# A change to a kernel

A Trainium2 kernel in Tile for eight cores. Each change is traced through the code before it is run; then its result is given, and at the end why.

## The inputs

From the reference program:

~~~python
kernel_name = 'mk_decoder_postln_d1_seqx_r8_10f5de'
~~~

The reference program's inputs, by name, type and shape, before any split over the cores:

~~~text
x: bfloat16 [16, 128, 128]
ctx_1024: bfloat16 [16, 77, 128]
L0_attn_W1: bfloat16 [128, 128]
L0_attn_W2: bfloat16 [128, 128]
L0_attn_W3: bfloat16 [128, 128]
L0_attn_Wo: bfloat16 [128, 128]
L0_xattn_Wq: bfloat16 [128, 128]
L0_ffn_gate_w: bfloat16 [128, 8]
L0_ffn_w1s: bfloat16 [8, 128, 512]
L0_ffn_w2s: bfloat16 [8, 512, 128]
L0_ffn_w3s: bfloat16 [8, 128, 512]
~~~

## The kernel

This version passes the check below.

~~~python
import math
import numpy as np
import ml_dtypes
import concourse.bass as bass
import concourse.tile as tile
from concourse import mybir
from concourse.replica_groups import get_cc_xor_peer_info
BF = mybir.dt.bfloat16
F32 = mybir.dt.float32
HF = mybir.dt.float16
U32 = mybir.dt.uint32
ACTF = mybir.ActivationFunctionType
ALU = mybir.AluOpType
AX = mybir.AxisListType
POOL = mybir.EngineType.Pool
PE = mybir.EngineType.PE
ACT = mybir.EngineType.Activation
DVE = mybir.EngineType.DVE
NB = 2
S = 128
D = 128
LK = 77
NE = 8
EPS = 1e-5
C_PM, C_MK, C_BM, C_I16, C_IO = 0, 128, 206, 214, 230
C_N = 238
def input_shard_spec():
    cores = ("core_a", "core_b", "hbm")
    return {"x": (cores, None, None), "ctx_1024": (cores, None, None)}
def _consts():
    t = np.zeros((128, C_N), np.float32)
    for c in range(8):
        for r in range(16):
            t[8 * r + c, C_PM + 16 * c + r] = 1.0
        t[16 * c:16 * c + 16, C_BM + c] = 1.0
    for p in range(128):
        t[p, C_I16 + p % 16] = 1.0
    t[:, C_IO:C_IO + 8] = np.arange(8)
    q = np.arange(128)[:, None]
    k = np.arange(LK)[None, :]
    t[:, C_MK:C_MK + LK] = np.where(k <= q, 0.0, -1e30)
    rope = np.zeros((128, 256), np.float32)
    inv = 1.0 / 10000.0 ** (np.arange(0, 16, 2, dtype=np.float32) / 16)
    pos = np.arange(128, dtype=np.float32)
    fr = np.repeat(pos[:, None] * inv[None, :], 2, axis=-1)
    cos, sin = np.cos(fr), np.sin(fr)
    order = np.array([8 * r + c for c in range(8) for r in range(16)])
    cosT, sinT = cos[order].T, sin[order].T
    for g in range(2):
        for blk in range(4):
            rows = slice(64 * g + 16 * blk, 64 * g + 16 * blk + 16)
            rope[rows, 0:128] = cosT if blk < 2 else sinT
            rope[rows, 128:256] = cosT if blk % 2 == 0 else sinT
    return t, rope
def kernel(tc: tile.TileContext, ins: dict, outs: list) -> None:
    nc = tc.nc
    out = outs[0]
    tab, rope = _consts()
    cdram = nc.inline_tensor(tab.astype(ml_dtypes.bfloat16), name="ktab")
    rdram = nc.inline_tensor(rope.astype(np.float16), name="krope")
    recv = nc.dram_tensor("recv", [NB, 8, 128, D], BF)
    import contextlib
    with contextlib.ExitStack() as st:
        sb = st.enter_context(tc.sbuf_pool(name="sb", bufs=1))
        wk = st.enter_context(tc.sbuf_pool(name="wk", bufs=3))
        pp = st.enter_context(tc.tile_pool(name="ps", bufs=1, space=bass.MemoryType.PSUM))
        tiles = _loads(tc, nc, ins, sb, cdram, rdram, recv)
        cc = st.enter_context(tc.collective(replica_groups=[list(range(8))], shared_outs=[recv[:]], sems=NB))
        with tc.manual_schedule(engines={PE, ACT, DVE, POOL}):
            mine = _compute(tc, nc, ins, sb, wk, pp, tiles)
        for b in range(NB):
            nc.scalar.dma_start(out=out[b], in_=mine[:, b])
        ndma = 4
        for arm in tc.SwitchCoreId(engines=[POOL], n=128):
            rank = arm.logical % 8
            if rank == 0:
                cc.wait_entry_barrier(synchronizes=[recv[:]])
                for b in range(NB):
                    cc.wait_inc(cc.sems[b], 7 * ndma, acquire=[recv[b]])
            else:
                peer = get_cc_xor_peer_info(arm.logical, rank)
                bits = [i for i in range(16) if peer.peer_dma_mask >> i & 1]
                k = (rank * ndma) % len(bits)
                use = (bits + bits)[k:k + ndma]
                mask = sum(1 << i for i in use)
                for b in range(NB):
                    cc.remote_dma(recv[b, rank], mine[:, b], remote_sem=cc.sems[b],
                                  pid=peer.peer_pid, routing_id=peer.peer_routing_id, dma_engine_mask=mask)
        orr = out.rearrange("(r b) (q s) h -> b r q (s h)", b=NB, q=16)
        for b in range(NB):
            nc.sync.dma_start(out=orr[b][1:8], in_=recv[b, 1:8].rearrange("r (q s) h -> r q (s h)", q=16))
def _loads(tc, nc, ins, sb, cdram, rdram, recv):
    def T(name, shape, dt):
        return sb.tile(shape, dt, name=name)
    xs = T("xs", [128, NB, D], BF)
    ct = T("ct", [128, C_N], BF)
    rt = T("rt", [128, 256], HF)
    w1, w2, w3, wo, wq = (T(n, [128, 128], BF) for n in ("w1", "w2", "w3", "wo", "wq"))
    cx = T("cx", [LK, NB, D], BF)
    gw = T("gw", [128, NE], BF)
    fw1 = T("fw1", [128, NE, 512], BF)
    fw3 = T("fw3", [128, NE, 512], BF)
    fw2 = T("fw2", [128, NE, 4, 128], BF)
    ident = T("ident", [128, 128], BF)
    R = T("R", [128, 8, 2, 16], BF)
    nm = [T(f"nm{b}", [128, 2, 64], BF) for b in range(NB)]
    vaug = [T(f"vaug{b}", [128, 8, 32], HF) for b in range(NB)]
    epst = T("epst", [128, 1], F32)
    half = T("half", [128, 1], F32)
    nc.sync.dma_start(out=w1[:], in_=ins["L0_attn_W1"][:, :])
    nc.scalar.dma_start(out=w2[:], in_=ins["L0_attn_W2"][:, :])
    nc.sync.dma_start(out=xs[:], in_=ins["x"].rearrange("b s e -> s b e"))
    nc.scalar.preload_act_table_set("natural_log_exp_and_others")
    nc.scalar.dma_start(out=w3[:], in_=ins["L0_attn_W3"][:, :])
    nc.sync.dma_start(out=rt[:], in_=rdram[:])
    nc.scalar.dma_start(out=ct[:], in_=cdram[:])
    nc.sync.dma_start(out=cx[:], in_=ins["ctx_1024"].rearrange("b s e -> s b e"))
    zero = T("zero", [128, 256], BF)
    nc.vector.memset(zero[:], 0.0)
    for b in range(NB):
        nc.sync.dma_start(out=recv[b, 1:8].rearrange("r (q s) h -> (r q) (s h)", q=64)[:, 0:256].rearrange("(j p) f -> p j f", p=64),
                          in_=zero[0:64].unsqueeze(1).to_broadcast([64, 7, 256]))
    return xs, ct, rt, w1, w2, w3, wo, wq, cx, gw, fw1, fw3, fw2, ident, R, nm, vaug, epst, half
def _compute(tc, nc, ins, sb, wk, pp, tiles):
    mm = nc.tensor.matmul
    V, A, G_ = nc.vector, nc.scalar, nc.gpsimd
    def ps(name, shape, bank, dt=F32):
        return pp.tile(shape, dt, name=name, offset=bank * 2048)
    def T(name, shape, dt):
        return sb.tile(shape, dt, name=name)
    (xs, ct, rt, w1, w2, w3, wo, wq, cx, gw, fw1, fw3, fw2, ident, R, nm, vaug, epst, half) = tiles
    w1r = ins["L0_ffn_w1s"].rearrange("e h i -> h e i")
    w3r = ins["L0_ffn_w3s"].rearrange("e h i -> h e i")
    w2r = ins["L0_ffn_w2s"].rearrange("e (p j) h -> p e j h", j=4)
    G_.memset(ident[:], 0.0)
    G_.affine_select(out=ident[:], in_=ident[:], compare_op=ALU.not_equal, fill=1.0, base=0,
                     pattern=[[-1, 128]], channel_multiplier=1)
    G_.dma_start(out=wq[:], in_=ins["L0_xattn_Wq"][:, :])
    G_.dma_start(out=wo[:], in_=ins["L0_attn_Wo"][:, :])
    G_.dma_start(out=gw[:], in_=ins["L0_ffn_gate_w"][:, :])
    for lo in (0, 4):
        nc.sync.dma_start(out=fw1[:, lo:lo + 4], in_=w1r[:, lo:lo + 4])
        nc.sync.dma_start(out=fw3[:, lo:lo + 4], in_=w3r[:, lo:lo + 4])
        nc.sync.dma_start(out=fw2[:, lo:lo + 4], in_=w2r[:, lo:lo + 4])
    V.memset(epst[:], EPS)
    V.memset(half[:], -0.5)
    for b in range(NB):
        V.memset(nm[b][:], 0.0)
        V.memset(vaug[b][:], 1.0)
    idv = ident[:].rearrange("p (c d two) -> p c d two", c=8, two=2)
    R1 = R[:, :, 1].rearrange("p c (d two) -> p c d two", two=2)
    V.tensor_copy(R[:, :, 0], ident[:].rearrange("p (c d) -> p c d", c=8))
    V.tensor_scalar(R1[:, :, :, 0], idv[:, :, :, 1], -1.0, None, ALU.mult)
    V.tensor_copy(R1[:, :, :, 1], idv[:, :, :, 0])
    wcq_p = ps("wcq_p", [128, 8, 2, 2, 16], 7)
    wck_p = ps("wck_p", [128, 8, 2, 32], 0)
    for t in range(2):
        mm(wcq_p[:, :, t], lhsT=w1[:], rhs=R[:, :, t].unsqueeze(2).to_broadcast([128, 8, 2, 16]),
           start=True, stop=True)
    mm(wck_p[:], lhsT=w2[:], rhs=R[:].rearrange("p c t d -> p c (t d)").unsqueeze(2).to_broadcast([128, 8, 2, 32]),
       start=True, stop=True)
    xT_p = ps("xT_p", [128, 4, 128], 6)
    for b in range(NB):
        mm(xT_p[:, b], lhsT=xs[:, b], rhs=ident[:], start=True, stop=True)
    mm(xT_p[:, 2], lhsT=w3[:], rhs=ident[:], start=True, stop=True)
    wc = T("wc", [128, 2, 8, 64], BF)
    xT = T("xT", [128, NB, 128], BF)
    w3T = T("w3T", [128, 128], BF)
    A.copy(wc[:, 0].rearrange("p c m -> p (c m)"), wcq_p[:].rearrange("p c t u d -> p (c t u d)"))
    V.tensor_copy(wc[:, 1].rearrange("p c m -> p (c m)"), wck_p[:].rearrange("p c u m -> p (c u m)"))
    A.copy(xT[:], xT_p[:, 0:2])
    A.copy(w3T[:], xT_p[:, 2])
    qk = [ps(f"qk{b}", [128, 2, 4, 8, 16], 2 + 2 * b) for b in range(NB)]
    def proj(b, w):
        for c in range(8):
            for g in range(2):
                mm(qk[b][64 * g:64 * g + 64, w, :, c, :], lhsT=wc[:, w, c], rhs=xT[:, b, 64 * g:64 * g + 64],
                   start=(c == 0), stop=(c == 7), skip_group_check=True)
    for w in range(2):
        proj(0, w)
    vt_p = ps("vt_p", [128, 512], 7)
    mm(vt_p[:, 0:256], lhsT=w3T[:], rhs=xT[:].rearrange("p b s -> p (b s)"), start=True, stop=True)
    for w in range(2):
        proj(1, w)
    wst = T("wst", [128, 6], F32)
    wmv = T("wmv", [128, 2], F32)
    wqc = T("wqc", [128, 128], HF)
    V.bn_stats(wst[:], wq[:])
    V.bn_aggr(wmv[:], wst[:])
    V.tensor_scalar(wqc[:], wq[:], wmv[:, 0:1], None, ALU.subtract)
    prep = ps("prep", [128, 3, 128], 6)
    mm(prep[:, 0], lhsT=wo[:], rhs=ident[:], start=True, stop=True)
    mm(prep[:, 1], lhsT=wq[:], rhs=ident[:], start=True, stop=True)
    mm(prep[:, 2], lhsT=wq[:], rhs=wqc[:], start=True, stop=True)
    ctx_p = vt_p[:, 256:256 + NB * LK].rearrange("p (b k) -> p b k", b=NB)
    for b in range(NB):
        mm(ctx_p[:, b], lhsT=cx[:, b], rhs=ident[0:LK, 0:LK], start=True, stop=True)
    tq = rt[:, 0:128].unsqueeze(1).to_broadcast([128, 4, 128])
    tk = rt[:, 128:256].unsqueeze(1).to_broadcast([128, 4, 128])
    qs = [T(f"q{b}", [128, 4, 128], HF) for b in range(NB)]
    ks = [T(f"k{b}", [128, 4, 128], HF) for b in range(NB)]
    raw = [[T(f"raw{b}{w}", [128, 4, 128], HF) for w in range(2)] for b in range(NB)]
    flat = lambda b, w: qk[b][:, w].rearrange("p i c r -> p i (c r)")
    vt = T("vt", [128, NB, 8, 16], HF)
    V.tensor_tensor(qs[0][:], flat(0, 0), tq, ALU.mult)
    A.copy(raw[0][1][:], flat(0, 1))
    V.tensor_tensor(ks[0][:], raw[0][1][:], tk, ALU.mult)
    A.copy(vt[:].rearrange("p b h r -> p (b h r)"), vt_p[:, 0:256])
    for w in range(2):
        A.copy(raw[1][w][:], flat(1, w))
    vexp = [T(f"vexp{b}", [128, 8, 8, 16], HF) for b in range(NB)]
    for b in range(NB):
        G_.tensor_tensor(
            vexp[b][:], vt[:, b].unsqueeze(2).to_broadcast([128, 8, 8, 16]),
            ct[:, C_BM:C_BM + 8].unsqueeze(1).unsqueeze(3).to_broadcast([128, 8, 8, 16]), ALU.mult)
    s_p = [ps(f"s{b}", [128, 2, 4, 128], 2 * b) for b in range(NB)]
    def scores(b):
        for i in range(4):
            for g in range(2):
                sl = slice(64 * g, 64 * g + 64)
                mm(s_p[b][:, g, i], lhsT=qs[b][sl, i], rhs=ks[b][sl, i], start=True, stop=True)
    def rmax(b, g):
        V.tensor_reduce(nm[b][:, g, 0:4], s_p[b][:, g], axis=AX.X, op=ALU.max, negate=True)
    wT = T("wT", [128, 2, 128], BF)
    Gs = T("Gs", [128, 128], HF)
    ctxT = T("ctxT", [128, NB, LK], BF)
    GC = T("GC", [128, NB, LK], HF)
    vx = T("vx", [LK, NB, D], HF)
    wop = T("wop", [128, 128], BF)
    A.copy(ctxT[:], ctx_p)
    A.copy(wT[:], prep[:, 0:2])
    A.mul(Gs[:], prep[:, 2], 1.0 / math.sqrt(D))
    scores(0)
    V.tensor_tensor(qs[1][:], raw[1][0][:], tq, ALU.mult)
    rmax(0, 0)
    V.tensor_tensor(ks[1][:], raw[1][1][:], tk, ALU.mult)
    rmax(0, 1)
    t_p = [ps(f"t{b}", [128, 2, 4, 128], 4 if b == 0 else 0) for b in range(NB)]
    pb = [None, None]
    nt = [T(f"nt{b}", [128, 128], BF) for b in range(NB)]
    E = [T(f"e{b}", [128, 2, 4, 128], HF) for b in range(NB)]
    def scoresT(b):
        for i in range(4):
            for g in range(2):
                sl = slice(64 * g, 64 * g + 64)
                mm(t_p[b][:, g, i], lhsT=ks[b][sl, i], rhs=qs[b][sl, i], start=(i == 0), stop=False,
                   skip_group_check=True)
    def nmT(b, g):
        sl = slice(64 * g, 64 * g + 64)
        mm(pb[b][sl, 0:128], lhsT=nm[b][:, g], rhs=ident[:], start=True, stop=True)
        A.copy(nt[b][sl], pb[b][sl, 0:128])
    def addmax(b, g):
        sl = slice(64 * g, 64 * g + 64)
        for i in range(4):
            sel = ident[sl, 64 * g + i:64 * g + i + 1].to_broadcast([64, 128])
            mm(t_p[b][:, g, i], lhsT=sel, rhs=nt[b][sl, :], start=False, stop=True, skip_group_check=True)
        A.activation(E[b][:, g], t_p[b][:, g], ACTF.Exp, scale=1.0 / math.sqrt(8.0))
    def vmm(b):
        for h in range(8):
            mm(pb[b][:, 128 + 16 * h:144 + 16 * h], lhsT=vexp[b][:, h].rearrange("p c r -> p (c r)"),
               rhs=ct[:, C_I16:C_I16 + 16], start=True, stop=True)
        A.copy(vaug[b][:, :, 0:16], pb[b][:, 128:256].rearrange("p (h d) -> p h d", h=8))
    pb[0] = ps("pb0", [128, 512], 6)
    scores(1)
    scoresT(0)
    nmT(0, 0)
    gc_p = vt_p[:, 0:NB * LK].rearrange("p (b k) -> p b k", b=NB)
    mm(gc_p, lhsT=Gs[:], rhs=ctxT[:], start=True, stop=True)
    mm(vt_p[:, 256:384], lhsT=ct[:, C_PM:C_PM + 128], rhs=wT[:, 0], start=True, stop=True)
    addmax(0, 0)
    A.copy(GC[:], gc_p)
    A.copy(wop[:], vt_p[:, 256:384])
    nmT(0, 1)
    rmax(1, 0)
    rmax(1, 1)
    addmax(0, 1)
    vmm(0)
    for b in range(NB):
        mm(vt_p[0:LK, 128 * b:128 * b + 128], lhsT=ctxT[:, b], rhs=wT[:, 1], start=True, stop=True)
    A.copy(vx[:], vt_p[0:LK, 0:256].rearrange("p (b d) -> p b d", b=NB))
    pb[1] = ps("pb1", [128, 512], 7)
    scoresT(1)
    for g in range(2):
        nmT(1, g)
    pa = [ps(f"pa{b}", [128, 512], 2 + b) for b in range(NB)]
    x2b = [T(f"x2b{b}", [128, 128], HF) for b in range(NB)]
    x2T = T("x2T", [128, NB, 128], HF)
    comb = [T(f"cm{b}", [128, NE], F32) for b in range(NB)]
    def chain(b):
        o_p = pb[b][:, 256:512].rearrange("p (h d) -> p h d", h=8)
        tl = lambda n, shape, dt: T(f"{n}{b}", shape, dt)
        z, zT_p = pa[b][:, 0:128], pa[b][:, 128:256]
        sc = pb[b][:, 0:LK]
        for h in range(8):
            mm(o_p[:, h, 0:17], lhsT=E[b][:, h // 4, h % 4], rhs=vaug[b][:, h, 0:17], start=True, stop=True)
        mm(z, lhsT=ident[:], rhs=xs[:, b], start=True, stop=False, skip_group_check=True)
        mm(zT_p, lhsT=xs[:, b], rhs=ident[:], start=False, stop=False, skip_group_check=True)
        mm(sc, lhsT=ident[:], rhs=ct[:, C_MK:C_MK + LK], start=True, stop=False)
        yield
        ri = tl("ri", [128, 8], F32)
        o2 = tl("o2", [128, 128], HF)
        V.reciprocal(ri[:], o_p[:, :, 16])
        V.tensor_tensor(o2[:].rearrange("p (h d) -> p h d", h=8), o_p[:, :, 0:16],
                        ri[:].unsqueeze(2).to_broadcast([128, 8, 16]), ALU.mult)
        yield
        zT = tl("zT", [128, 128], HF)
        mm(zT_p, lhsT=o2[:], rhs=wop[:], start=False, stop=True, skip_group_check=True)
        mm(z, lhsT=wop[:], rhs=o2[:], start=False, stop=True, skip_group_check=True)
        A.copy(zT[:], zT_p)
        s6, mv, lg, rs = (tl("sa", [128, 6], F32), tl("ma", [128, 2], F32), tl("la", [128, 1], F32),
                          tl("ra", [128, 1], F32))
        V.bn_stats(s6[:], z)
        V.bn_aggr(mv[:], s6[:])
        yield
        mm(sc, lhsT=zT[:], rhs=GC[:, b], start=False, stop=True)
        A.activation(lg[:], mv[:, 1:2], ACTF.Ln, bias=epst[:, 0:1])
        A.activation(rs[:], lg[:], ACTF.Exp, scale=-0.5)
        yield
        mx = tl("mx", [128, 1], F32)
        nx = tl("nx", [128, 1], F32)
        V.tensor_reduce(mx[:], sc, axis=AX.X, op=ALU.max, negate=True)
        V.tensor_tensor(nx[:], mx[:], rs[:], ALU.mult)
        yield
        pr = tl("pr", [128, LK], HF)
        sumx = tl("sumx", [128, 1], F32)
        A.activation(pr[:], sc, ACTF.Exp, bias=nx[:, 0:1], scale=rs[:, 0:1], accum_out=sumx[:, 0:1])
        x1 = tl("x1", [128, 128], F32)
        V.tensor_scalar(x1[:], z, mv[:, 0:1], rs[:, 0:1], ALU.subtract, ALU.mult)
        yield
        rx = tl("rx", [128, 1], F32)
        pt_p = pb[b][0:LK, 128:256]
        pT = tl("pT", [LK, 128], HF)
        mm(pt_p, lhsT=pr[:], rhs=ident[:], start=True, stop=True)
        V.reciprocal(rx[:], sumx[:])
        A.copy(pT[:], pt_p)
        yield
        pv = pa[b][:, 256:384]
        t2 = tl("t2", [128, 128], F32)
        mm(pv, lhsT=pT[:], rhs=vx[:, b], start=True, stop=True)
        V.scalar_tensor_tensor(t2[:], pv, rx[:, 0:1], x1[:], ALU.mult, ALU.add)
        yield
        s6, mv, lg, rs = (tl("sb", [128, 6], F32), tl("mb", [128, 2], F32), tl("lb", [128, 1], F32),
                          tl("rb", [128, 1], F32))
        V.bn_stats(s6[:], t2[:])
        V.bn_aggr(mv[:], s6[:])
        yield
        A.activation(lg[:], mv[:, 1:2], ACTF.Ln, bias=epst[:, 0:1])
        A.activation(rs[:], lg[:], ACTF.Exp, scale=-0.5)
        yield
        V.tensor_scalar(x2b[b][:], t2[:], mv[:, 0:1], rs[:, 0:1], ALU.subtract, ALU.mult)
        yield
        x2_p = pb[b][:, 256:384]
        mm(x2_p, lhsT=x2b[b][:], rhs=ident[:], start=True, stop=True)
        yield
        if b == NB - 1:
            A.preload_act_table_set("silu_and_others")
        A.copy(x2T[:, b], x2_p)
        yield
    c0, c1 = chain(0), chain(1)
    next(c0)
    next(c0)
    addmax(1, 0)
    next(c0)
    addmax(1, 1)
    vmm(1)
    next(c1)
    done = object()
    live = [c0, c1]
    while live:
        for c in list(live):
            if next(c, done) is done:
                live.remove(c)
    def router(b):
        lg_p = pb[b][:, 384:392]
        mm(lg_p, lhsT=x2T[:, b], rhs=gw[:], start=True, stop=True)
        tl = lambda n, shape, dt=F32: T(f"{n}{b}", shape, dt)
        lg, m8, i8, i8f = tl("lgt", [128, NE]), tl("m8", [128, 8]), tl("i8", [128, 8], U32), tl("i8f", [128, 8])
        dd, th, p1, ca, cb = tl("dd", [128, 1]), tl("th", [128, 1]), tl("p1", [128, 2]), tl("ca", [128, NE]), tl("cb", [128, NE])
        io8 = tl("io8", [128, NE])
        G_.tensor_copy(io8[:], ct[:, C_IO:C_IO + 8])
        V.tensor_copy(lg[:], lg_p)
        V.max(m8[:], lg[:])
        V.max_index(i8[:], m8[:], lg[:])
        G_.tensor_tensor(dd[:], m8[:, 0:1], m8[:, 1:2], ALU.subtract)
        A.activation(th[:], dd[:], ACTF.Tanh, scale=0.5)
        G_.tensor_copy(i8f[:], i8[:])
        G_.tensor_scalar(p1[:, 0:1], th[:], 0.5, 0.5, ALU.mult, ALU.add)
        G_.tensor_scalar(p1[:, 1:2], th[:], -0.5, 0.5, ALU.mult, ALU.add)
        G_.tensor_scalar(ca[:], io8[:], i8f[:, 0:1], p1[:, 0:1], ALU.is_equal, ALU.mult)
        G_.tensor_scalar(cb[:], io8[:], i8f[:, 1:2], p1[:, 1:2], ALU.is_equal, ALU.mult)
        G_.tensor_tensor(comb[b][:], ca[:], cb[:], ALU.add)
    mine = T("mine", [128, NB, D], BF)
    acc = [x2b[b][:] for b in range(NB)]
    units = ([(0, (0,)), (1, (0,)), (0, (1,)), (1, (1,))] + [(e, (0, 1)) for e in range(2, 6)]
             + [(6, (0,)), (7, (0,)), (6, (1,)), (7, (1,))])
    n = 0
    def first(e, bs):
        nonlocal n
        nb = len(bs)
        rhs = x2T[:, bs[0]:bs[0] + nb].rearrange("p b s -> p (b s)")
        per = 4 // nb
        its = []
        for c0 in range(0, 4, per):
            h1 = ps(f"h1_{n}", [128, per, 128 * nb], n % 2)
            h3 = ps(f"h3_{n}", [128, per, 128 * nb], 4 + n % 2)
            n += 1
            for j in range(per):
                mm(h1[:, j], lhsT=fw1[:, e, c0 + j::4], rhs=rhs, start=True, stop=True)
            for j in range(per):
                mm(h3[:, j], lhsT=fw3[:, e, c0 + j::4], rhs=rhs, start=True, stop=True)
            sl = wk.tile([128, per, 128 * nb], BF, name="sl")
            it = wk.tile([128, per, 128 * nb], BF, name="it")
            A.activation(sl[:], h1[:], ACTF.Silu)
            V.tensor_tensor(it[:], h3[:], sl[:], ALU.mult)
            its.append(it)
            yield its, per
    def second(e, bs, its, per, y_p, part):
        nb = len(bs)
        for k in range(nb):
            for j in range(per):
                mm(y_p[:, k], lhsT=its[part][:, j, 128 * k:128 * k + 128], rhs=fw2[:, e, part * per + j],
                   start=(part == 0 and k == 0 and j == 0), stop=(part == 4 // per - 1 and j == per - 1),
                   skip_group_check=True)
    def evac(u, e, bs, y_p):
        tail = e == 7 or (e == 6 and bs == (1,))
        if tail:
            for k, b in enumerate(bs):
                a = wk.tile([128, 128], F32, name=f"acc{b}")
                V.scalar_tensor_tensor(a[:], y_p[:, k], comb[b][:, e:e + 1], acc[b], ALU.mult, ALU.add)
                acc[b] = a[:]
            return
        for k, b in enumerate(bs):
            ysc = wk.tile([128, 128], F32, name=f"ysc{b}")
            a = wk.tile([128, 128], F32, name=f"acc{b}")
            A.activation(ysc[:], y_p[:, k], ACTF.Identity, scale=comb[b][:, e:e + 1])
            G_.tensor_tensor(a[:], acc[b], ysc[:], ALU.add)
            acc[b] = a[:]
    def ln3_stats(b):
        s6, mv, ve, rs = (T(f"sc{b}", [128, 6], F32), T(f"mc{b}", [128, 2], F32), T(f"vc{b}", [128, 1], F32),
                          T(f"rc{b}", [128, 1], F32))
        V.bn_stats(s6[:], acc[b])
        V.bn_aggr(mv[:], s6[:])
        if b == 0:
            G_.tensor_scalar(ve[:], mv[:, 1:2], EPS, 1.0, ALU.add, ALU.mult)
            G_.tensor_tensor(rs[:], ve[:], half[:], ALU.pow)
        else:
            A.activation(ve[:], mv[:, 1:2], ACTF.Ln, bias=epst[:, 0:1])
            A.activation(rs[:], ve[:], ACTF.Exp, scale=-0.5)
        return mv, rs
    def ln3_norm(b, mv, rs):
        V.tensor_scalar(mine[:, b], acc[b], mv[:, 0:1], rs[:, 0:1], ALU.subtract, ALU.mult)
    router(0)
    pend = []
    stats0 = None
    for u, (e, bs) in enumerate(units):
        y_p = ps(f"y{u}", [128, len(bs), 128], 2 + u % 2)
        part = 0
        for its, per in first(e, bs):
            pend.append((u, e, bs, list(its), per, y_p, part))
            part += 1
            if len(pend) > 1:
                u_, e_, bs_, its_, per_, y_, part_ = pend.pop(0)
                second(e_, bs_, its_, per_, y_, part_)
                if part_ == 4 // per_ - 1:
                    evac(u_, e_, bs_, y_)
                    if (e_, bs_) == (7, (0,)):
                        stats0 = ln3_stats(0)
        if u == 1:
            router(1)
    A.preload_act_table_set("natural_log_exp_and_others")
    u_, e_, bs_, its_, per_, y_, part_ = pend.pop(0)
    ln3_norm(0, *stats0)
    second(e_, bs_, its_, per_, y_, part_)
    evac(u_, e_, bs_, y_)
    ln3_norm(1, *ln3_stats(1))
    return mine
~~~

## The check

Each version is built for the chip and then run in the instruction-level simulator with its race detector on. The run must end, and the outputs must be finite and agree with the reference within bounds. A version can fail by a data race, a semaphore race, a deadlock, NaN or inf, wrong values, a read of memory that it has not written, or a refusal by the build. The simulator fills memory that was never written with NaN and refuses most reads of bytes that still belong to an earlier tile. Tile gives a tile its slot at its first write; tiles of one tag take their slots in the order in which the code first writes them, while other ready work may be reordered; a deadlock over slots is found when the kernel is built.

## Change 1, to the kernel above

~~~diff
--- before.py
+++ after.py
@@ -64,10 +64,8 @@
         sb = st.enter_context(tc.sbuf_pool(name="sb", bufs=1))
         wk = st.enter_context(tc.sbuf_pool(name="wk", bufs=3))
         pp = st.enter_context(tc.tile_pool(name="ps", bufs=1, space=bass.MemoryType.PSUM))
-        tiles = _loads(tc, nc, ins, sb, cdram, rdram, recv)
-        cc = st.enter_context(tc.collective(replica_groups=[list(range(8))], shared_outs=[recv[:]], sems=NB))
         with tc.manual_schedule(engines={PE, ACT, DVE, POOL}):
-            mine = _compute(tc, nc, ins, sb, wk, pp, tiles)
+            cc, mine = _compute(tc, nc, st, ins, sb, wk, pp, cdram, rdram, recv)
         for b in range(NB):
             nc.scalar.dma_start(out=out[b], in_=mine[:, b])
         ndma = 4
@@ -89,7 +87,11 @@
         orr = out.rearrange("(r b) (q s) h -> b r q (s h)", b=NB, q=16)
         for b in range(NB):
             nc.sync.dma_start(out=orr[b][1:8], in_=recv[b, 1:8].rearrange("r (q s) h -> r q (s h)", q=16))
-def _loads(tc, nc, ins, sb, cdram, rdram, recv):
+def _compute(tc, nc, st, ins, sb, wk, pp, cdram, rdram, recv):
+    mm = nc.tensor.matmul
+    V, A, G_ = nc.vector, nc.scalar, nc.gpsimd
+    def ps(name, shape, bank, dt=F32):
+        return pp.tile(shape, dt, name=name, offset=bank * 2048)
     def T(name, shape, dt):
         return sb.tile(shape, dt, name=name)
     xs = T("xs", [128, NB, D], BF)
@@ -102,213 +104,233 @@
     fw3 = T("fw3", [128, NE, 512], BF)
     fw2 = T("fw2", [128, NE, 4, 128], BF)
     ident = T("ident", [128, 128], BF)
+    cen = T("cen", [128, 128], BF)
     R = T("R", [128, 8, 2, 16], BF)
     nm = [T(f"nm{b}", [128, 2, 64], BF) for b in range(NB)]
     vaug = [T(f"vaug{b}", [128, 8, 32], HF) for b in range(NB)]
     epst = T("epst", [128, 1], F32)
     half = T("half", [128, 1], F32)
+    zero = T("zero", [64, 256], BF)
+    io8 = T("io8", [128, NE], F32)
+    G_.memset(ident[:], 0.0)
+    G_.affine_select(out=ident[:], in_=ident[:], compare_op=ALU.not_equal, fill=1.0, base=0,
+                     pattern=[[-1, 128]], channel_multiplier=1)
     nc.sync.dma_start(out=w1[:], in_=ins["L0_attn_W1"][:, :])
-    nc.scalar.dma_start(out=w2[:], in_=ins["L0_attn_W2"][:, :])
-    nc.sync.dma_start(out=xs[:], in_=ins["x"].rearrange("b s e -> s b e"))
-    nc.scalar.preload_act_table_set("natural_log_exp_and_others")
-    nc.scalar.dma_start(out=w3[:], in_=ins["L0_attn_W3"][:, :])
+    A.dma_start(out=xs[:], in_=ins["x"].rearrange("b s e -> s b e"))
+    nc.sync.dma_start(out=w2[:], in_=ins["L0_attn_W2"][:, :])
+    G_.dma_start(out=wq[:], in_=ins["L0_xattn_Wq"][:, :])
+    A.preload_act_table_set("natural_log_exp_and_others")
+    A.dma_start(out=w3[:], in_=ins["L0_attn_W3"][:, :])
+    G_.dma_start(out=wo[:], in_=ins["L0_attn_Wo"][:, :])
     nc.sync.dma_start(out=rt[:], in_=rdram[:])
-    nc.scalar.dma_start(out=ct[:], in_=cdram[:])
+    A.dma_start(out=ct[:], in_=cdram[:])
     nc.sync.dma_start(out=cx[:], in_=ins["ctx_1024"].rearrange("b s e -> s b e"))
-    zero = T("zero", [128, 256], BF)
-    nc.vector.memset(zero[:], 0.0)
-    for b in range(NB):
-        nc.sync.dma_start(out=recv[b, 1:8].rearrange("r (q s) h -> (r q) (s h)", q=64)[:, 0:256].rearrange("(j p) f -> p j f", p=64),
-                          in_=zero[0:64].unsqueeze(1).to_broadcast([64, 7, 256]))
-    return xs, ct, rt, w1, w2, w3, wo, wq, cx, gw, fw1, fw3, fw2, ident, R, nm, vaug, epst, half
-def _compute(tc, nc, ins, sb, wk, pp, tiles):
-    mm = nc.tensor.matmul
-    V, A, G_ = nc.vector, nc.scalar, nc.gpsimd
-    def ps(name, shape, bank, dt=F32):
-        return pp.tile(shape, dt, name=name, offset=bank * 2048)
-    def T(name, shape, dt):
-        return sb.tile(shape, dt, name=name)
-    (xs, ct, rt, w1, w2, w3, wo, wq, cx, gw, fw1, fw3, fw2, ident, R, nm, vaug, epst, half) = tiles
+    G_.dma_start(out=gw[:], in_=ins["L0_ffn_gate_w"][:, :])
     w1r = ins["L0_ffn_w1s"].rearrange("e h i -> h e i")
     w3r = ins["L0_ffn_w3s"].rearrange("e h i -> h e i")
     w2r = ins["L0_ffn_w2s"].rearrange("e (p j) h -> p e j h", j=4)
-    G_.memset(ident[:], 0.0)
-    G_.affine_select(out=ident[:], in_=ident[:], compare_op=ALU.not_equal, fill=1.0, base=0,
-                     pattern=[[-1, 128]], channel_multiplier=1)
-    G_.dma_start(out=wq[:], in_=ins["L0_xattn_Wq"][:, :])
-    G_.dma_start(out=wo[:], in_=ins["L0_attn_Wo"][:, :])
-    G_.dma_start(out=gw[:], in_=ins["L0_ffn_gate_w"][:, :])
     for lo in (0, 4):
         nc.sync.dma_start(out=fw1[:, lo:lo + 4], in_=w1r[:, lo:lo + 4])
         nc.sync.dma_start(out=fw3[:, lo:lo + 4], in_=w3r[:, lo:lo + 4])
         nc.sync.dma_start(out=fw2[:, lo:lo + 4], in_=w2r[:, lo:lo + 4])
+        if lo == 0:
+            for b in range(NB):
+                nc.sync.dma_start(
+                    out=recv[b, 1:8].rearrange("r (q s) h -> (r q) (s h)", q=64).rearrange("(j p) f -> p j f", p=64),
+                    in_=zero[:].unsqueeze(1).to_broadcast([64, 7, 256]))
+    V.memset(zero[:], 0.0)
     V.memset(epst[:], EPS)
     V.memset(half[:], -0.5)
     for b in range(NB):
         V.memset(nm[b][:], 0.0)
-        V.memset(vaug[b][:], 1.0)
     idv = ident[:].rearrange("p (c d two) -> p c d two", c=8, two=2)
     R1 = R[:, :, 1].rearrange("p c (d two) -> p c d two", two=2)
     V.tensor_copy(R[:, :, 0], ident[:].rearrange("p (c d) -> p c d", c=8))
     V.tensor_scalar(R1[:, :, :, 0], idv[:, :, :, 1], -1.0, None, ALU.mult)
     V.tensor_copy(R1[:, :, :, 1], idv[:, :, :, 0])
+    V.tensor_scalar(cen[:], ident[:], -1.0 / D, None, ALU.add)
+    for b in range(NB):
+        V.memset(vaug[b][:], 1.0)
     wcq_p = ps("wcq_p", [128, 8, 2, 2, 16], 7)
-    wck_p = ps("wck_p", [128, 8, 2, 32], 0)
+    xT_p = [ps("xT_p0", [128, 128], 6), ps("xT_p1", [128, 128], 5)]
+    wck_p = [ps("wck_p0", [128, 4, 2, 32], 0), ps("wck_p1", [128, 4, 2, 32], 4)]
+    wc = T("wc", [128, 2, 8, 64], BF)
+    xT = T("xT", [128, NB, 128], BF)
+    w3T = T("w3T", [128, 128], BF)
     for t in range(2):
         mm(wcq_p[:, :, t], lhsT=w1[:], rhs=R[:, :, t].unsqueeze(2).to_broadcast([128, 8, 2, 16]),
            start=True, stop=True)
-    mm(wck_p[:], lhsT=w2[:], rhs=R[:].rearrange("p c t d -> p c (t d)").unsqueeze(2).to_broadcast([128, 8, 2, 32]),
-       start=True, stop=True)
-    xT_p = ps("xT_p", [128, 4, 128], 6)
-    for b in range(NB):
-        mm(xT_p[:, b], lhsT=xs[:, b], rhs=ident[:], start=True, stop=True)
-    mm(xT_p[:, 2], lhsT=w3[:], rhs=ident[:], start=True, stop=True)
-    wc = T("wc", [128, 2, 8, 64], BF)
-    xT = T("xT", [128, NB, 128], BF)
-    w3T = T("w3T", [128, 128], BF)
     A.copy(wc[:, 0].rearrange("p c m -> p (c m)"), wcq_p[:].rearrange("p c t u d -> p (c t u d)"))
-    V.tensor_copy(wc[:, 1].rearrange("p c m -> p (c m)"), wck_p[:].rearrange("p c u m -> p (c u m)"))
-    A.copy(xT[:], xT_p[:, 0:2])
-    A.copy(w3T[:], xT_p[:, 2])
-    qk = [ps(f"qk{b}", [128, 2, 4, 8, 16], 2 + 2 * b) for b in range(NB)]
+    for b in range(NB):
+        mm(xT_p[b][:], lhsT=xs[:, b], rhs=ident[:], start=True, stop=True)
+    V.tensor_copy(xT[:, 0], xT_p[0][:])
+    A.copy(xT[:, 1], xT_p[1][:])
+    for t in range(2):
+        mm(wck_p[t][:], lhsT=w2[:], rhs=R[:, 4 * t:4 * t + 4].rearrange("p c t d -> p c (t d)").unsqueeze(2)
+           .to_broadcast([128, 4, 2, 32]), start=True, stop=True)
+    wst = T("wst", [128, 6], F32)
+    wmv = T("wmv", [128, 2], F32)
+    wqc = T("wqc", [128, 128], HF)
+    V.tensor_copy(wc[:, 1, 0:4].rearrange("p c m -> p (c m)"), wck_p[0][:].rearrange("p c u m -> p (c u m)"))
+    A.copy(wc[:, 1, 4:8].rearrange("p c m -> p (c m)"), wck_p[1][:].rearrange("p c u m -> p (c u m)"))
+    qk = [[ps(f"qk{b}{w}", [128, 4, 8, 16], 2 + 2 * b + w) for w in range(2)] for b in range(NB)]
     def proj(b, w):
         for c in range(8):
             for g in range(2):
-                mm(qk[b][64 * g:64 * g + 64, w, :, c, :], lhsT=wc[:, w, c], rhs=xT[:, b, 64 * g:64 * g + 64],
+                mm(qk[b][w][64 * g:64 * g + 64, :, c, :], lhsT=wc[:, w, c], rhs=xT[:, b, 64 * g:64 * g + 64],
                    start=(c == 0), stop=(c == 7), skip_group_check=True)
-    for w in range(2):
-        proj(0, w)
-    vt_p = ps("vt_p", [128, 512], 7)
-    mm(vt_p[:, 0:256], lhsT=w3T[:], rhs=xT[:].rearrange("p b s -> p (b s)"), start=True, stop=True)
-    for w in range(2):
-        proj(1, w)
-    wst = T("wst", [128, 6], F32)
-    wmv = T("wmv", [128, 2], F32)
-    wqc = T("wqc", [128, 128], HF)
+    tq = rt[:, 0:128].unsqueeze(1).to_broadcast([128, 4, 128])
+    tk = rt[:, 128:256].unsqueeze(1).to_broadcast([128, 4, 128])
+    qs = [T(f"q{b}", [128, 4, 128], HF) for b in range(NB)]
+    ks = [T(f"k{b}", [128, 4, 128], HF) for b in range(NB)]
+    raw = [T(f"raw{w}", [128, 4, 128], HF) for w in range(2)]
+    flat = lambda b, w: qk[b][w][:].rearrange("p i c r -> p i (c r)")
+    proj(0, 0)
+    V.tensor_tensor(qs[0][:], flat(0, 0), tq, ALU.mult)
+    w3_p = ps("w3_p", [128, 128], 1)
+    mm(w3_p[:], lhsT=w3[:], rhs=ident[:], start=True, stop=True)
+    A.copy(w3T[:], w3_p[:])
+    proj(0, 1)
+    V.tensor_tensor(ks[0][:], flat(0, 1), tk, ALU.mult)
     V.bn_stats(wst[:], wq[:])
     V.bn_aggr(wmv[:], wst[:])
     V.tensor_scalar(wqc[:], wq[:], wmv[:, 0:1], None, ALU.subtract)
     prep = ps("prep", [128, 3, 128], 6)
-    mm(prep[:, 0], lhsT=wo[:], rhs=ident[:], start=True, stop=True)
-    mm(prep[:, 1], lhsT=wq[:], rhs=ident[:], start=True, stop=True)
-    mm(prep[:, 2], lhsT=wq[:], rhs=wqc[:], start=True, stop=True)
-    ctx_p = vt_p[:, 256:256 + NB * LK].rearrange("p (b k) -> p b k", b=NB)
-    for b in range(NB):
-        mm(ctx_p[:, b], lhsT=cx[:, b], rhs=ident[0:LK, 0:LK], start=True, stop=True)
-    tq = rt[:, 0:128].unsqueeze(1).to_broadcast([128, 4, 128])
-    tk = rt[:, 128:256].unsqueeze(1).to_broadcast([128, 4, 128])
-    qs = [T(f"q{b}", [128, 4, 128], HF) for b in range(NB)]
-    ks = [T(f"k{b}", [128, 4, 128], HF) for b in range(NB)]
-    raw = [[T(f"raw{b}{w}", [128, 4, 128], HF) for w in range(2)] for b in range(NB)]
-    flat = lambda b, w: qk[b][:, w].rearrange("p i c r -> p i (c r)")
+    mm(prep[:, 0], lhsT=wq[:], rhs=cen[:], start=True, stop=True)
+    mm(prep[:, 1], lhsT=wo[:], rhs=ident[:], start=True, stop=True)
+    vt_p = ps("vt_p", [128, 256], 7)
+    mm(vt_p[:], lhsT=w3T[:], rhs=xT[:].rearrange("p b s -> p (b s)"), start=True, stop=True)
     vt = T("vt", [128, NB, 8, 16], HF)
-    V.tensor_tensor(qs[0][:], flat(0, 0), tq, ALU.mult)
-    A.copy(raw[0][1][:], flat(0, 1))
-    V.tensor_tensor(ks[0][:], raw[0][1][:], tk, ALU.mult)
-    A.copy(vt[:].rearrange("p b h r -> p (b h r)"), vt_p[:, 0:256])
-    for w in range(2):
-        A.copy(raw[1][w][:], flat(1, w))
+    A.copy(vt[:].rearrange("p b h r -> p (b h r)"), vt_p[:])
     vexp = [T(f"vexp{b}", [128, 8, 8, 16], HF) for b in range(NB)]
     for b in range(NB):
         G_.tensor_tensor(
             vexp[b][:], vt[:, b].unsqueeze(2).to_broadcast([128, 8, 8, 16]),
             ct[:, C_BM:C_BM + 8].unsqueeze(1).unsqueeze(3).to_broadcast([128, 8, 8, 16]), ALU.mult)
-    s_p = [ps(f"s{b}", [128, 2, 4, 128], 2 * b) for b in range(NB)]
+    for w in range(2):
+        proj(1, w)
+        A.copy(raw[w][:], flat(1, w))
+    mm(prep[:, 2], lhsT=wq[:], rhs=wqc[:], start=True, stop=True)
+    wT = T("wT", [128, 2, 128], BF)
+    Gs = T("Gs", [128, 128], HF)
+    A.copy(wT[:], prep[:, 0:2])
+    A.mul(Gs[:], prep[:, 2], 1.0 / math.sqrt(D))
+    s_p = [[ps(f"s{b}{g}", [128, 4, 128], 2 * b + g) for g in range(2)] for b in range(NB)]
+    t_p = [[ps(f"t{b}{g}", [128, 4, 128], (4 if b == 0 else 0) + g) for g in range(2)] for b in range(NB)]
+    nt = [T(f"nt{b}", [128, 128], BF) for b in range(NB)]
+    E = [T(f"e{b}", [128, 2, 4, 128], HF) for b in range(NB)]
     def scores(b):
         for i in range(4):
             for g in range(2):
                 sl = slice(64 * g, 64 * g + 64)
-                mm(s_p[b][:, g, i], lhsT=qs[b][sl, i], rhs=ks[b][sl, i], start=True, stop=True)
+                mm(s_p[b][g][:, i], lhsT=qs[b][sl, i], rhs=ks[b][sl, i], start=True, stop=True)
+    def scoresT(b):
+        for i in range(4):
+            for g in range(2):
+                sl = slice(64 * g, 64 * g + 64)
+                mm(t_p[b][g][:, i], lhsT=ks[b][sl, i], rhs=qs[b][sl, i], start=(i == 0), stop=False,
+                   skip_group_check=True)
     def rmax(b, g):
-        V.tensor_reduce(nm[b][:, g, 0:4], s_p[b][:, g], axis=AX.X, op=ALU.max, negate=True)
-    wT = T("wT", [128, 2, 128], BF)
-    Gs = T("Gs", [128, 128], HF)
+        V.tensor_reduce(nm[b][:, g, 0:4], s_p[b][g][:], axis=AX.X, op=ALU.max, negate=True)
+    def nmT(b, g):
+        sl = slice(64 * g, 64 * g + 64)
+        n_p = ps(f"n{b}{g}", [128, 128], 7)
+        mm(n_p[sl], lhsT=nm[b][:, g], rhs=ident[:], start=True, stop=True)
+        A.copy(nt[b][sl], n_p[sl])
+    def addmax(b, g):
+        sl = slice(64 * g, 64 * g + 64)
+        for i in range(4):
+            sel = ident[sl, 64 * g + i:64 * g + i + 1].to_broadcast([64, 128])
+            mm(t_p[b][g][:, i], lhsT=sel, rhs=nt[b][sl, :], start=False, stop=True, skip_group_check=True)
+    def expo(b, g):
+        A.activation(E[b][:, g], t_p[b][g][:], ACTF.Exp, scale=1.0 / math.sqrt(8.0))
+    def vmm(b):
+        v_p = ps(f"v_p{b}", [128, 8, 16], 7)
+        for h in range(8):
+            mm(v_p[:, h], lhsT=vexp[b][:, h].rearrange("p c r -> p (c r)"),
+               rhs=ct[:, C_I16:C_I16 + 16], start=True, stop=True)
+        A.copy(vaug[b][:, :, 0:16], v_p[:])
     ctxT = T("ctxT", [128, NB, LK], BF)
     GC = T("GC", [128, NB, LK], HF)
     vx = T("vx", [LK, NB, D], HF)
     wop = T("wop", [128, 128], BF)
-    A.copy(ctxT[:], ctx_p)
-    A.copy(wT[:], prep[:, 0:2])
-    A.mul(Gs[:], prep[:, 2], 1.0 / math.sqrt(D))
+    o_p = [None, None]
+    pa = [None, None]
+    pz = [None, None]
+    BA, BB, BC = (2, 7), (6, 3), (4, 5)
+    def av(b, g):
+        if g == 0:
+            o_p[b] = ps(f"o_p{b}", [128, 8, 32], BB[b])
+        for h in range(4 * g, 4 * g + 4):
+            mm(o_p[b][:, h, 0:17], lhsT=E[b][:, g, h % 4], rhs=vaug[b][:, h, 0:17], start=True, stop=True)
+    def resid(b):
+        pa[b] = ps(f"pa{b}", [128, 128], BA[b])
+        pz[b] = ps(f"pz{b}", [128, 128], BC[b])
+        mm(pz[b][:], lhsT=xs[:, b], rhs=ident[:], start=True, stop=False)
+        mm(pa[b][:], lhsT=ident[:], rhs=xs[:, b], start=True, stop=False)
     scores(0)
-    V.tensor_tensor(qs[1][:], raw[1][0][:], tq, ALU.mult)
+    V.tensor_tensor(qs[1][:], raw[0][:], tq, ALU.mult)
     rmax(0, 0)
-    V.tensor_tensor(ks[1][:], raw[1][1][:], tk, ALU.mult)
+    V.tensor_tensor(ks[1][:], raw[1][:], tk, ALU.mult)
     rmax(0, 1)
-    t_p = [ps(f"t{b}", [128, 2, 4, 128], 4 if b == 0 else 0) for b in range(NB)]
-    pb = [None, None]
-    nt = [T(f"nt{b}", [128, 128], BF) for b in range(NB)]
-    E = [T(f"e{b}", [128, 2, 4, 128], HF) for b in range(NB)]
-    def scoresT(b):
-        for i in range(4):
-            for g in range(2):
-                sl = slice(64 * g, 64 * g + 64)
-                mm(t_p[b][:, g, i], lhsT=ks[b][sl, i], rhs=qs[b][sl, i], start=(i == 0), stop=False,
-                   skip_group_check=True)
-    def nmT(b, g):
-        sl = slice(64 * g, 64 * g + 64)
-        mm(pb[b][sl, 0:128], lhsT=nm[b][:, g], rhs=ident[:], start=True, stop=True)
-        A.copy(nt[b][sl], pb[b][sl, 0:128])
-    def addmax(b, g):
-        sl = slice(64 * g, 64 * g + 64)
-        for i in range(4):
-            sel = ident[sl, 64 * g + i:64 * g + i + 1].to_broadcast([64, 128])
-            mm(t_p[b][:, g, i], lhsT=sel, rhs=nt[b][sl, :], start=False, stop=True, skip_group_check=True)
-        A.activation(E[b][:, g], t_p[b][:, g], ACTF.Exp, scale=1.0 / math.sqrt(8.0))
-    def vmm(b):
-        for h in range(8):
-            mm(pb[b][:, 128 + 16 * h:144 + 16 * h], lhsT=vexp[b][:, h].rearrange("p c r -> p (c r)"),
-               rhs=ct[:, C_I16:C_I16 + 16], start=True, stop=True)
-        A.copy(vaug[b][:, :, 0:16], pb[b][:, 128:256].rearrange("p (h d) -> p h d", h=8))
-    pb[0] = ps("pb0", [128, 512], 6)
+    ctx_p = ps("ctx_p", [128, NB, LK], 6)
+    for b in range(NB):
+        mm(ctx_p[:, b], lhsT=cx[:, b], rhs=ident[0:LK, 0:LK], start=True, stop=True)
+    A.copy(ctxT[:], ctx_p[:])
+    scoresT(0)
+    gc_p = ps("gc_p", [128, NB, LK], 6)
+    mm(gc_p[:], lhsT=Gs[:], rhs=ctxT[:], start=True, stop=True)
+    nmT(0, 0)
+    A.copy(GC[:], gc_p[:])
     scores(1)
-    scoresT(0)
-    nmT(0, 0)
-    gc_p = vt_p[:, 0:NB * LK].rearrange("p (b k) -> p b k", b=NB)
-    mm(gc_p, lhsT=Gs[:], rhs=ctxT[:], start=True, stop=True)
-    mm(vt_p[:, 256:384], lhsT=ct[:, C_PM:C_PM + 128], rhs=wT[:, 0], start=True, stop=True)
+    wop_p = ps("wop_p", [128, 128], 6)
+    mm(wop_p[:], lhsT=ct[:, C_PM:C_PM + 128], rhs=wT[:, 1], start=True, stop=True)
+    A.copy(wop[:], wop_p[:])
     addmax(0, 0)
-    A.copy(GC[:], gc_p)
-    A.copy(wop[:], vt_p[:, 256:384])
+    vx_p = ps("vx_p", [LK, NB, D], 6)
+    for b in range(NB):
+        mm(vx_p[:, b], lhsT=ctxT[:, b], rhs=wT[:, 0], start=True, stop=True)
     nmT(0, 1)
+    expo(0, 0)
     rmax(1, 0)
     rmax(1, 1)
+    scoresT(1)
     addmax(0, 1)
     vmm(0)
-    for b in range(NB):
-        mm(vt_p[0:LK, 128 * b:128 * b + 128], lhsT=ctxT[:, b], rhs=wT[:, 1], start=True, stop=True)
-    A.copy(vx[:], vt_p[0:LK, 0:256].rearrange("p (b d) -> p b d", b=NB))
-    pb[1] = ps("pb1", [128, 512], 7)
-    scoresT(1)
-    for g in range(2):
-        nmT(1, g)
-    pa = [ps(f"pa{b}", [128, 512], 2 + b) for b in range(NB)]
+    A.copy(vx[:], vx_p[:])
+    nmT(1, 0)
+    expo(0, 1)
+    av(0, 0)
+    addmax(1, 0)
+    nmT(1, 1)
+    expo(1, 0)
+    resid(0)
+    addmax(1, 1)
+    av(0, 1)
+    vmm(1)
+    av(1, 0)
+    resid(1)
+    G_.tensor_copy(io8[:], ct[:, C_IO:C_IO + 8])
+    cc = st.enter_context(tc.collective(replica_groups=[list(range(8))], shared_outs=[recv[:]], sems=NB))
     x2b = [T(f"x2b{b}", [128, 128], HF) for b in range(NB)]
     x2T = T("x2T", [128, NB, 128], HF)
     comb = [T(f"cm{b}", [128, NE], F32) for b in range(NB)]
     def chain(b):
-        o_p = pb[b][:, 256:512].rearrange("p (h d) -> p h d", h=8)
-        tl = lambda n, shape, dt: T(f"{n}{b}", shape, dt)
-        z, zT_p = pa[b][:, 0:128], pa[b][:, 128:256]
-        sc = pb[b][:, 0:LK]
-        for h in range(8):
-            mm(o_p[:, h, 0:17], lhsT=E[b][:, h // 4, h % 4], rhs=vaug[b][:, h, 0:17], start=True, stop=True)
-        mm(z, lhsT=ident[:], rhs=xs[:, b], start=True, stop=False, skip_group_check=True)
-        mm(zT_p, lhsT=xs[:, b], rhs=ident[:], start=False, stop=False, skip_group_check=True)
+        tl = lambda n, shape, dt=F32: T(f"{n}{b}", shape, dt)
+        z, zT_p = pa[b][:], pz[b][:]
+        ri, o2 = tl("ri", [128, 8]), tl("o2", [128, 128], HF)
+        V.reciprocal(ri[:], o_p[b][:, :, 16])
+        V.tensor_tensor(o2[:].rearrange("p (h d) -> p h d", h=8), o_p[b][:, :, 0:16],
+                        ri[:].unsqueeze(2).to_broadcast([128, 8, 16]), ALU.mult)
+        yield
+        sc_p = ps(f"sc{b}", [128, LK], BB[b])
+        sc = sc_p[:]
+        zT = tl("zT", [128, 128], HF)
+        mm(zT_p, lhsT=o2[:], rhs=wop[:], start=False, stop=True)
+        mm(z, lhsT=wop[:], rhs=o2[:], start=False, stop=True)
         mm(sc, lhsT=ident[:], rhs=ct[:, C_MK:C_MK + LK], start=True, stop=False)
-        yield
-        ri = tl("ri", [128, 8], F32)
-        o2 = tl("o2", [128, 128], HF)
-        V.reciprocal(ri[:], o_p[:, :, 16])
-        V.tensor_tensor(o2[:].rearrange("p (h d) -> p h d", h=8), o_p[:, :, 0:16],
-                        ri[:].unsqueeze(2).to_broadcast([128, 8, 16]), ALU.mult)
-        yield
-        zT = tl("zT", [128, 128], HF)
-        mm(zT_p, lhsT=o2[:], rhs=wop[:], start=False, stop=True, skip_group_check=True)
-        mm(z, lhsT=wop[:], rhs=o2[:], start=False, stop=True, skip_group_check=True)
         A.copy(zT[:], zT_p)
-        s6, mv, lg, rs = (tl("sa", [128, 6], F32), tl("ma", [128, 2], F32), tl("la", [128, 1], F32),
-                          tl("ra", [128, 1], F32))
+        s6, mv, lg, rs = tl("sa", [128, 6]), tl("ma", [128, 2]), tl("la", [128, 1]), tl("ra", [128, 1])
         V.bn_stats(s6[:], z)
         V.bn_aggr(mv[:], s6[:])
         yield
@@ -316,54 +338,44 @@
         A.activation(lg[:], mv[:, 1:2], ACTF.Ln, bias=epst[:, 0:1])
         A.activation(rs[:], lg[:], ACTF.Exp, scale=-0.5)
         yield
-        mx = tl("mx", [128, 1], F32)
-        nx = tl("nx", [128, 1], F32)
-        V.tensor_reduce(mx[:], sc, axis=AX.X, op=ALU.max, negate=True)
-        V.tensor_tensor(nx[:], mx[:], rs[:], ALU.mult)
-        yield
-        pr = tl("pr", [128, LK], HF)
-        sumx = tl("sumx", [128, 1], F32)
-        A.activation(pr[:], sc, ACTF.Exp, bias=nx[:, 0:1], scale=rs[:, 0:1], accum_out=sumx[:, 0:1])
-        x1 = tl("x1", [128, 128], F32)
+        mx, dif = tl("mx", [128, 1]), tl("dif", [128, LK])
+        V.tensor_reduce(mx[:], sc, axis=AX.X, op=ALU.max)
+        V.tensor_scalar(dif[:], sc, mx[:, 0:1], None, ALU.subtract)
+        yield
+        pr, sumx, x1 = tl("pr", [128, LK], HF), tl("sumx", [128, 1]), tl("x1", [128, 128])
+        A.activation(pr[:], dif[:], ACTF.Exp, scale=rs[:, 0:1], accum_out=sumx[:, 0:1])
         V.tensor_scalar(x1[:], z, mv[:, 0:1], rs[:, 0:1], ALU.subtract, ALU.mult)
         yield
-        rx = tl("rx", [128, 1], F32)
-        pt_p = pb[b][0:LK, 128:256]
-        pT = tl("pT", [LK, 128], HF)
-        mm(pt_p, lhsT=pr[:], rhs=ident[:], start=True, stop=True)
+        rx, pT = tl("rx", [128, 1]), tl("pT", [LK, 128], HF)
+        pt_p = ps(f"pt{b}", [LK, 128], BB[b])
+        mm(pt_p[:], lhsT=pr[:], rhs=ident[:], start=True, stop=True)
         V.reciprocal(rx[:], sumx[:])
-        A.copy(pT[:], pt_p)
-        yield
-        pv = pa[b][:, 256:384]
-        t2 = tl("t2", [128, 128], F32)
-        mm(pv, lhsT=pT[:], rhs=vx[:, b], start=True, stop=True)
-        V.scalar_tensor_tensor(t2[:], pv, rx[:, 0:1], x1[:], ALU.mult, ALU.add)
-        yield
-        s6, mv, lg, rs = (tl("sb", [128, 6], F32), tl("mb", [128, 2], F32), tl("lb", [128, 1], F32),
-                          tl("rb", [128, 1], F32))
-        V.bn_stats(s6[:], t2[:])
-        V.bn_aggr(mv[:], s6[:])
-        yield
-        A.activation(lg[:], mv[:, 1:2], ACTF.Ln, bias=epst[:, 0:1])
+        A.copy(pT[:], pt_p[:])
+        yield
+        pv = ps(f"pv{b}", [128, 128], BB[b])
+        t2, jk, ss = tl("t2", [128, 128]), tl("jk", [128, 128]), tl("ss", [128, 1])
+        mm(pv[:], lhsT=pT[:], rhs=vx[:, b], start=True, stop=True)
+        V.scalar_tensor_tensor(t2[:], pv[:], rx[:, 0:1], x1[:], ALU.mult, ALU.add)
+        V.scalar_tensor_tensor(jk[:], t2[:], 1.0, t2[:], ALU.mult, ALU.mult, accum_out=ss[:])
+        yield
+        lg, rs = tl("lb", [128, 1]), tl("rb", [128, 1])
+        A.activation(lg[:], ss[:], ACTF.Ln, bias=epst[:, 0:1], scale=1.0 / D)
         A.activation(rs[:], lg[:], ACTF.Exp, scale=-0.5)
-        yield
-        V.tensor_scalar(x2b[b][:], t2[:], mv[:, 0:1], rs[:, 0:1], ALU.subtract, ALU.mult)
-        yield
-        x2_p = pb[b][:, 256:384]
-        mm(x2_p, lhsT=x2b[b][:], rhs=ident[:], start=True, stop=True)
-        yield
         if b == NB - 1:
             A.preload_act_table_set("silu_and_others")
-        A.copy(x2T[:, b], x2_p)
+        yield
+        V.tensor_scalar(x2b[b][:], t2[:], rs[:, 0:1], None, ALU.mult)
+        yield
+        x2_p = ps(f"x2_p{b}", [128, 128], BB[b])
+        mm(x2_p[:], lhsT=x2b[b][:], rhs=ident[:], start=True, stop=True)
+        V.tensor_copy(x2T[:, b], x2_p[:])
         yield
     c0, c1 = chain(0), chain(1)
     next(c0)
+    expo(1, 1)
     next(c0)
-    addmax(1, 0)
+    av(1, 1)
     next(c0)
-    addmax(1, 1)
-    vmm(1)
-    next(c1)
     done = object()
     live = [c0, c1]
     while live:
@@ -371,14 +383,12 @@
             if next(c, done) is done:
                 live.remove(c)
     def router(b):
-        lg_p = pb[b][:, 384:392]
-        mm(lg_p, lhsT=x2T[:, b], rhs=gw[:], start=True, stop=True)
+        lg_p = ps(f"lg_p{b}", [128, NE], BB[b])
+        mm(lg_p[:], lhsT=x2T[:, b], rhs=gw[:], start=True, stop=True)
         tl = lambda n, shape, dt=F32: T(f"{n}{b}", shape, dt)
         lg, m8, i8, i8f = tl("lgt", [128, NE]), tl("m8", [128, 8]), tl("i8", [128, 8], U32), tl("i8f", [128, 8])
         dd, th, p1, ca, cb = tl("dd", [128, 1]), tl("th", [128, 1]), tl("p1", [128, 2]), tl("ca", [128, NE]), tl("cb", [128, NE])
-        io8 = tl("io8", [128, NE])
-        G_.tensor_copy(io8[:], ct[:, C_IO:C_IO + 8])
-        V.tensor_copy(lg[:], lg_p)
+        V.tensor_copy(lg[:], lg_p[:])
         V.max(m8[:], lg[:])
         V.max_index(i8[:], m8[:], lg[:])
         G_.tensor_tensor(dd[:], m8[:, 0:1], m8[:, 1:2], ALU.subtract)
@@ -453,7 +463,7 @@
     pend = []
     stats0 = None
     for u, (e, bs) in enumerate(units):
-        y_p = ps(f"y{u}", [128, len(bs), 128], 2 + u % 2)
+        y_p = ps(f"y{u}", [128, len(bs), 128], (2, 7)[u % 2])
         part = 0
         for its, per in first(e, bs):
             pend.append((u, e, bs, list(its), per, y_p, part))
@@ -473,4 +483,4 @@
     second(e_, bs_, its_, per_, y_, part_)
     evac(u_, e_, bs_, y_)
     ln3_norm(1, *ln3_stats(1))
-    return mine
+    return cc, mine
~~~

### Trace

1. The diff, in order.
   - `kernel`: `_loads` goes; `_compute` now creates the collective `cc` and returns it with `mine`.
   - Setup: new tiles `cen`, `zero` ([64, 256]) and `io8`; loads move to other queues; the `recv` fill moves behind the first three expert loads; `V.memset(zero[:], 0.0)` moves below that loop.
   - Projections: `xT_p`, `wck_p`, `qk` and `w3_p` are split over banks 0 to 7.
   - `prep[:, 0]` becomes centred `wq`, and `prep[:, 1]` becomes `wo`.
   - Attention: `s_p` and `t_p` are one tile per bank; `n_p` and `v_p` use bank 7; `av`, `resid` and `expo` are new, with `BA, BB, BC = (2, 7), (6, 3), (4, 5)`.
   - `chain`: the softmax uses `dif`, and the second norm uses a sum of squares without a mean.
   - Router: `lg_p` goes to `BB[b]` and `io8` is shared. `y_p` goes to banks 2 and 7.

2. Fill shapes. `recv[b, 1:8]` is [7, 128, 128]. With `q=64`, s is 2 and `(s h)` is 256, so dropping `[:, 0:256]` changes nothing. `(r q)` is 448 = 7 × 64, which matches `p=64` and j = 7. The source is [64, 256] broadcast to [64, 7, 256]. Shapes agree.

3. Who writes `zero` before the fill reads it? In the old code `nc.vector.memset(zero[:], 0.0)` stood directly above the fill loop. In the new code the lines come in this order: `for lo in (0, 4):`, three loads of `fw1`, `fw3`, `fw2` for experts 0 to 3, then for `lo == 0` two `nc.sync.dma_start(... in_=zero[:].unsqueeze(1)...)`. After the second trip (`lo == 4`, three more loads) comes `V.memset(zero[:], 0.0)`. Both fills, b = 0 and b = 1, are therefore traced before any write of `zero`.

4. Can the schedule put the memset ahead? Dependencies are built from tile accesses in the order traced. For a read followed by a write, the edge is write-after-read: the memset must wait for the fills. Nothing creates an edge from the memset to the fills. The SP queue is not among `engines={PE, ACT, DVE, POOL}`, but that freedom does not reverse an edge. No other line writes `zero`: the only mentions are its `T(...)`, the two fills and the memset. `T` only names the tile; a slot comes with the first write, which here follows the reads. So 64 partitions × 512 bytes are read with no writer.

5. Does the later course rescue it? The remote writes into `recv[b, rank]` could overwrite the fill for the rows received, but that concerns the destination. The source read itself is of unwritten bytes, on every schedule. The remaining places follow briefly.

6. Early banks. `wcq_p` uses bank 7, `xT_p` banks 6 and 5, and `wck_p` banks 0 and 4. `qk` for batch 0 uses 2 and 3, for batch 1 it uses 4 and 5. `proj(1, 0)` is written after the copies of `wck_p[1]` (bank 4) and `xT_p[1]` (bank 5). `prep` in bank 6 follows the copy of `xT_p[0]`. `w3_p` in bank 1 precedes `s01`, and is copied to `w3T` first. These reuses follow their last reads in code.

7. Attention banks. `s00`, `s01` use 0 and 1, `s10`, `s11` use 2 and 3, `t00`, `t01` use 4 and 5, `t10`, `t11` use 0 and 1. `scoresT(1)` comes after both `rmax(0, g)`, so 0 and 1 are free. `t00` follows `A.copy(raw[0][:], flat(1, 0))`. Bank 6 goes `prep`, `ctx_p`, `gc_p`, `wop_p`, `vx_p`, `o_p0`, each copied out before the next first write. Bank 7 goes `vt_p`, `n00`, `n01`, `v_p0`, `n10`, `n11`, `v_p1`, then `pa1`; each has its copy above the next. `pz0` in bank 4 follows `expo(0, 0)`; `pz1` in bank 5 follows `expo(0, 1)`. These close.

8. Accumulation bits. The Trainium skill's PSUM page says a `first_mm` matmul clears the bits over its whole bank in the quadrants it writes. Does one open group clear another? In `scoresT` the i = 0 matmul of each bank has `start=True`, and i = 1, 2, 3 find clear bits and overwrite; `addmax` then adds. `pz` and `pa` now have a bank each, so their two-step sums are alone. In `proj` the start at c = 0 spans all four i columns only at c, and the same matmul shape repeats with `start=(c == 0)` for disjoint columns, groups g landing in separate quadrants. Closed.

9. Chain producers. `expo(1, 1)` follows `addmax(1, 1)`, and `av(1, 1)` follows it. The three `next(c0)` calls reach only `o_p[0]`, `sc0`, `GC` and `ct`, all written earlier; `c1` starts in the `live` loop after `av(1, 1)`. `sc{b}` takes bank `BB[b]` after `o_p` was read for `ri` and `o2`.

10. Mathematics. `cen` holds 127/128 on the diagonal and -1/128 elsewhere, both exact in bf16. `prep[:, 0]` is then `wq` transposed with its mean over the output dimension removed, so `vx` rows, and `pv`, have mean near zero. `x1` is already normalised to zero mean, so `t2` has mean near zero and the sum of squares scaled by 1/D stands for the variance. `wop` correctly reads `wT[:, 1]`. `dif` scaled by `rs` equals the old exponent with its bias. Values hold up.

11. Operands. `V.scalar_tensor_tensor(jk[:], t2[:], 1.0, t2[:], ...)` has both inputs in SBUF starting at partition 0. GpSimd's `io8` copy and `vexp` product touch only SBUF. `y_p` in banks 2 and 7 follows the last reads of `pa0` and `pa1`; `lg_p` is in 6 and 3.

12. Weighing. The bank moves and the arithmetic close. The two fills from `zero` precede its only write, and the traced order keeps them there on every schedule, early in the run. The forecast is a refusal of that read as memory never written. A less likely form is a complaint at build about a tile without a slot, or NaN carried through `recv`.

Verdict before the run: it reads memory that it has not written, or goes out of bounds (chance of passing: 6 in 100).

### Result

The version read memory that it had not written, or went out of bounds.

~~~text
concourse.bass_interp.WorkerFailure: Worker process crashed during simulation: 1 (exit code 1), 2 (exit code 1), 3 (exit code 1), 4 (exit code 1), 5 (exit code 1), 6 (exit code 1), 7 (exit code 1), 8 (exit code 1)
Worker 1 raised RuntimeError: Attempt to read data for sbuf tensor zero_127 (id: 28) accessed memory that's uninitialized
(The other workers' errors are in this exception's `raised`, and on stderr.)
~~~

## Trying a fix

Steps 3 and 4 found this fault: `zero_127` is the tile `zero`, which the two `recv` fills read ahead of `V.memset(zero[:], 0.0)`. Worker 1 reports it, and all eight workers exit with code 1. The memset has to stand above the loop over `lo`.

~~~diff
--- before.py
+++ after.py
@@ -130,4 +130,5 @@
     w3r = ins["L0_ffn_w3s"].rearrange("e h i -> h e i")
     w2r = ins["L0_ffn_w2s"].rearrange("e (p j) h -> p e j h", j=4)
+    V.memset(zero[:], 0.0)
     for lo in (0, 4):
         nc.sync.dma_start(out=fw1[:, lo:lo + 4], in_=w1r[:, lo:lo + 4])
@@ -139,5 +140,4 @@
                     out=recv[b, 1:8].rearrange("r (q s) h -> (r q) (s h)", q=64).rearrange("(j p) f -> p j f", p=64),
                     in_=zero[:].unsqueeze(1).to_broadcast([64, 7, 256]))
-    V.memset(zero[:], 0.0)
     V.memset(epst[:], EPS)
     V.memset(half[:], -0.5)
~~~

The memset becomes the first write of `zero`, so both fills depend on it and read all 64 × 256 elements written. The fills keep their new place behind the first three expert loads, and no tile is added. What remains open is what the early stop hid: the collective created inside the manual schedule, the many reuses of banks 6 and 7, and the new variance. Those close on paper, so a pass is likely. Chance of passing: 85 in 100.

The patched version passed the check.

The run confirms the cure: with the memset traced above the loop, both fills wait for it, and the banks, the centred `wq` and the new collective place that the early stop had hidden pass too. The patched version was not run on a chip. The patch gives up nothing of the change, since the memset stays the first vector instruction. Directly under `if lo == 0:` would also do; no run tried it.

## Why change 1 failed

The rule is Tile's own: dependencies are tracked from the accesses as traced. A read traced before the write gives the later write a wait on the read, and gives the read no wait at all. The kernel before the change was protected by `nc.vector.memset(zero[:], 0.0)` directly above its fill loop.

On a chip (not run) the fills would copy stray SBUF bytes into `recv[b, 1:8]`. By the code, only the core with `rank == 0` receives: the seven others send it `cc.remote_dma(recv[b, rank], mine[:, b], ...)`, which covers all seven rows there before the final read that `cc.wait_inc(..., acquire=[recv[b]])` holds back. On those seven other cores nothing overwrites the fill, and the last `nc.sync.dma_start(out=orr[b][1:8], ...)` would copy the stray bytes into their `out`, so the objection is not the checker's alone.

The trace in hindsight. The forecast was right. Steps 3 and 4 decided it, and they hold.

Step 1 is false where it lists "new tiles `cen`, `zero` ([64, 256]) and `io8`": `zero` existed as [128, 256] and `io8` existed once per batch in `router`; only `cen` is new. It also miscounts in "banks 0 to 7": the four tiles it names use banks 0 to 6, and bank 7 holds `wcq_p`.

Step 9 is false in "reach only `o_p[0]`, `sc0`, `GC` and `ct`": those three steps also use `wop`, `pa[0]`, `pz[0]`, `ident` and `epst`. All are written earlier, so its closing holds.

The doubt in step 12 about a complaint at build is settled: the build finished and the simulation raised the error. The pass of the patched version agrees with steps 6 to 11, which found no second fault.

To carry over. When a change moves an instruction that reads a tile or one that writes it, check that the writes of the bytes read are still traced above the read, since Tile orders accesses as traced and will not pull a later write forward.
